# A change to a kernel

A Trainium2 kernel in raw Bass. Each change is traced through the code before it is run; then its result is given, and at the end why.

## The inputs

The reference program's inputs, by name, type and shape:

~~~text
x: float32 [4096, 128]
adj: float32 [4096, 4096]
L0_gnn_W1: float32 [128, 128]
L0_gnn_f1: float32 [4096]
L0_gnn_W2: float32 [128, 128]
L0_gnn_f2: float32 [4096]
L1_gnn_W1: float32 [128, 128]
L1_gnn_W2: float32 [128, 128]
L1_gnn_Wf: float32 [128, 128]
~~~

## The kernel

This version passes the check below.

~~~python
import numpy as np
import concourse.bass as bass
import concourse.mybir as mybir
F32 = mybir.dt.float32
F32R = mybir.dt.float32r
ALU = mybir.AluOpType
ACT = mybir.ActivationFunctionType
P = 128
N = 4096
D = 128
IB = 512
NI = N // IB
RC = IB // P
TC = 2
TW = TC * IB
NT = N // (TC * P)
KEPT = 2
NS = NT - KEPT
LEAD = 3
RING = 7
SPLITS = 4
TANHS = 4
POOL_PASS = 3
POOL_STEPS = (5, 11)
LAST = 4
SHORT = 6
NSHORT = NT // 2
EPS = 1e-5
def build(nc, adj, x_rows, x_cols, weights, filters, identity, out):
    base = nc.sbuf_base
    place = [(base + 31) // 32 * 32]
    def sb(name, free, dtype, at=None):
        if at is None:
            at = place[0]
            place[0] += -(-free * 4 // 32) * 32
        return nc.alloc_sbuf_tensor_at(name, [P, free], dtype, offset=at), at
    v = [[None, None], [None, None]]
    v[0][0], _ = sb("v_even_high", N, F32R)
    v[0][1], _ = sb("v_even_low", N, F32R)
    v[1][0], odd_at = sb("v_odd_high", N, F32R)
    v[1][1], odd_low_at = sb("v_odd_low", N, F32R)
    x_t, _ = sb("x_t", N, F32, odd_at)
    tanh_tiles, _ = sb("tanh_tiles", TANHS * TW, F32, odd_at)
    late_tiles, _ = sb("late_tiles", KEPT * TW, F32, odd_low_at)
    kept, kept_at = sb("kept", NI * KEPT * TW, F32)
    kept_r, _ = sb("kept_r", NI * KEPT * TW, F32R, kept_at)
    KB = KEPT * TW
    H4_HIGH, H4_LOW, H3, RESIDUAL = 0, IB, 2 * IB, 3 * IB
    ring, _ = sb("ring", RING * TW, F32)
    high, _ = sb("high", SPLITS * TW, F32R)
    low, _ = sb("low", SPLITS * TW, F32R)
    h3_high, _ = sb("h3_high", 2 * IB, F32R)
    h3_low, _ = sb("h3_low", 2 * IB, F32R)
    out_t, _ = sb("out_t", IB, F32)
    rows, _ = sb("rows", IB, F32)
    x1_t, _ = sb("x1_t", IB, F32)
    w, _ = sb("w", 5 * D, F32)
    filt, _ = sb("filt", 2 * NI * RC, F32)
    ident, _ = sb("ident", P, F32)
    stats, _ = sb("stats", RC * 6, F32)
    moments, _ = sb("moments", RC * 2, F32)
    variance, _ = sb("variance", RC, F32)
    rstd, _ = sb("rstd", RC, F32)
    power, _ = sb("power", RC, F32)
    minus, _ = sb("minus", RC, F32)
    shift, _ = sb("shift", RC, F32)
    assert place[0] <= nc.sbuf_usable_end, (place[0], nc.sbuf_usable_end)
    acc = nc.alloc_psum_tensor("acc", [P, 2 * IB], F32)
    score = nc.alloc_psum_tensor("score", [P, 2 * TW], F32)
    small = nc.alloc_psum_tensor("small", [P, IB], F32)
    small2 = nc.alloc_psum_tensor("small2", [P, IB], F32)
    sem = {}
    for name in (
        "weights_loaded", "late_loaded", "x_loaded", "stored",
        "tile_used", "rows_ready", "x1t_ready", "h34_ready", "score_ready",
        "high_ready", "out_t_ready", "v_high_ready", "x1t_copied", "h3_copied", "h4_high_ready",
        "h3_high_ready", "tanh_ready", "norm_ready",
        "low_ready", "rows_taken", "v_low_ready", "stats_ready", "stats_seen", "moments_ready", "variance_ready",
        "h4_low_ready", "signed_ready", "last_norm_ready",
        "power_ready", "pool_low_ready", "rstd_ready", "partial_ready", "residual_ready", "h3_low_ready", "shift_ready", "minus_ready",
    ):
        sem[name] = nc.alloc_semaphore(name)
    ring_loaded = [nc.alloc_semaphore(f"ring_loaded{s}") for s in range(RING)]
    xt_loaded = [nc.alloc_semaphore(f"xt_loaded{g}") for g in range(NI)]
    def tile_at(n, short=False):
        if short:
            return KEPT + RING + n if n < NSHORT - 1 else KEPT - 1
        return KEPT + n if n < NS else n - NS
    EARLY_STEPS = tuple(n for n in range(NT) if tile_at(n) not in [tile_at(k, True) for k in range(NSHORT)])
    EARLY_GROUPS = max(tile_at(n) for n in EARLY_STEPS) * TC // RC + 1
    def tile_in(n, block, short=False):
        if n < (NSHORT - 1 if short else NS):
            return ring[:, (n % RING) * TW:(n % RING + 1) * TW]
        return kept[:, bass.ds(block * KB + tile_at(n, short) * TW, TW)]
    def tile_in_last(t):
        if t < NS:
            return ring[:, (t % RING) * TW:(t % RING + 1) * TW]
        return late_tiles[:, (t - NS) * TW:(t - NS + 1) * TW]
    def split_slot(buffer, t):
        return buffer[:, (t % SPLITS) * TW:(t % SPLITS + 1) * TW]
    def tanh_slot(t):
        return tanh_tiles[:, (t % TANHS) * TW:(t % TANHS + 1) * TW]
    def bank(block):
        return acc[:, bass.ds((block % 2) * IB, IB)]
    def early_bank(block):
        return score[:, bass.ds(block * IB - SHORT * IB, IB)]
    def group(buffer, g):
        return buffer[:, bass.ds(g * IB, IB)]
    def kept_part(buffer, block, part):
        return buffer[:, bass.ds(block * KB + part, IB)]
    def chunk(c):
        return slice(c * D, (c + 1) * D)
    def weight(k):
        return w[:, k * D:(k + 1) * D]
    W1, W2, W3, W4, WF = range(5)
    def tiles_before(q, I, short=False):
        if short:
            return I * NSHORT + (NI * NT + SHORT * (NT - NSHORT))
        return I * NT + (q * NI * NT - (NI - SHORT) * (NT - NSHORT) * (q > 1))
    def wait_tile_loaded(eng, q, I, n, short=False):
        if short:
            fills = I + (NI * 2 + SHORT + 1)
        else:
            fills = I * 2 + (q * NI * 2 - (NI - SHORT) * (q > 1) + n // RING + 1)
        eng.wait_ge(ring_loaded[n % RING], fills * 16)
    def pool_steps(q):
        return POOL_STEPS if q == POOL_PASS else ()
    def wait_low(eng, q, I, n, short=False):
        if n < 0 and not short:
            I, n = I - 1, n + NT
            if isinstance(I, int) and I < 0:
                q, I = q - 1, NI - 1
        helped = pool_steps(q)
        if n in helped:
            eng.wait_ge(sem["pool_low_ready"], I * len(helped) + (helped.index(n) + 1))
        else:
            if short:
                before = tiles_before(q, I, True)
            else:
                before = I * (NT - len(helped)) + (tiles_before(q, 0) - NI * len(POOL_STEPS) * (q > POOL_PASS))
            eng.wait_ge(sem["low_ready"], before + (n + 1 - sum(k <= n for k in helped)))
    AHEAD = dict(evacuate=3, transpose=1, take=5, split=6, split_low=7, add=4, stats=5, moments=6,
                 norm=8, transpose2=7, x1t=10, project=9, project_out=12, project2=11, h4_low=13,
                 hf=14, hf_low=15)
    CLOSE = dict(evacuate=1, transpose=2, add=4, stats=5, moments=6, norm=9, transpose2=9, x1t=10,
                 project=10, project_out=11, project2=11, h4_low=11, hf=12, hf_low=12)
    FIRST = dict(evacuate=0, transpose=1, add=2, stats=3, moments=3, norm=5, transpose2=6, x1t=7,
                 project=8, project_out=9, project2=9, h4_low=10, hf=10, hf_low=10)
    FIRST_GROUP = tile_at(0) * TC // RC
    H3_SPLIT = 10
    block = nc.Block()
    block.__enter__()
    @block.sync
    def _(sp):
        def load_tile(row, n, tile):
            nc.sync.dma_start(ring[:, (n % RING) * TW:(n % RING + 1) * TW],
                              adj[bass.ds((row * NT + tile) * P, P), :]).then_inc(ring_loaded[n % RING], 16)
        def wait_slot(q, I, n, short=False):
            if short:
                wait_low(sp, q, I, n - NSHORT, True)
            elif q == 2 and isinstance(I, int) and n < RING:
                wait_low(sp, 1, NI - 1, n, True)
            else:
                wait_low(sp, q, I, n - RING if n >= RING else n - RING - KEPT)
        def load_pair(buffer, offset, row, tile):
            dst = buffer[:, bass.ds(offset, KB)].rearrange("p (t n) -> p t n", t=KEPT)
            src = adj[bass.ds((row * NT + tile) * P, KEPT * P), :].rearrange("(t p) n -> p t n", p=P)
            nc.sync.dma_start(dst, src).then_inc(sem["late_loaded"], 16)
        def load_x(I):
            nc.sync.dma_start(kept_part(kept, I, RESIDUAL),
                              x_rows[bass.ds(I * P, P), :]).then_inc(sem["x_loaded"], 16)
        def store_rows(J):
            sp.wait_ge(sem["norm_ready"], NI + J + 1)
            nc.sync.dma_start(out[bass.ds(J * P, P), :], rows[:, :]).then_inc(sem["stored"], 16)
        sp.sem_inc(sem["stored"], 16)
        nc.sync.dma_start(w[:, :], weights[:, :]).then_inc(sem["weights_loaded"], 16)
        nc.sync.dma_start(filt[:, :], filters[:, :]).then_inc(sem["weights_loaded"], 16)
        nc.sync.dma_start(ident[:, :], identity[:, :]).then_inc(sem["weights_loaded"], 16)
        def load_x_t(g):
            nc.sync.dma_start(x_t[:, g * IB:(g + 1) * IB],
                              x_cols[:, g * IB:(g + 1) * IB]).then_inc(xt_loaded[g], 16)
        load_x_t(FIRST_GROUP)
        for n in range(NS):
            if n >= RING:
                wait_slot(0, 0, n)
            load_tile(0, n, tile_at(n))
            if n + 1 < NI:
                load_x_t((FIRST_GROUP + n + 1) % NI)
            if n == RING:
                load_pair(kept, 0, 0, 0)
        with sp.Fori(1, NI) as I:
            for n in range(NS):
                wait_slot(0, I, n)
                load_tile(I, n, tile_at(n))
                if n == RING:
                    sp.wait_ge(sem["late_loaded"], I * 16)
                    load_pair(kept, I * KB, I, 0)
        for q in range(1, LAST):
            for n in range(NS):
                wait_slot(q, 0, n)
                load_tile(0, n, tile_at(n))
            with sp.Fori(1, SHORT if q == 1 else NI) as I:
                for n in range(NS):
                    wait_slot(q, I, n)
                    load_tile(I, n, tile_at(n))
                    if q == 3 and n == RING:
                        wait_low(sp, 3, I, -1)
                        load_x(I - 1)
            if q == 1:
                with sp.Fori(SHORT, NI) as I:
                    for n in range(NSHORT - 1):
                        wait_slot(q, I, n, True)
                        load_tile(I, n, tile_at(n, True))
        for n in range(NS):
            if n >= RING:
                sp.wait_ge(sem["signed_ready"], n - RING + 1)
            else:
                wait_slot(LAST, 0, n)
            load_tile(0, n, n)
            if n == RING:
                wait_low(sp, LAST, 0, -1)
                load_x(NI - 1)
            if n == RING + 1:
                sp.wait_ge(sem["tile_used"], tiles_before(LAST, 0))
                load_pair(late_tiles, 0, 0, NS)
        with sp.Fori(1, NI) as I:
            for n in range(NS):
                sp.wait_ge(sem["signed_ready"],
                           I * NT + (n - RING + 1 if n >= RING else n - RING + 1 - KEPT))
                load_tile(I, n, n)
                if n == RING + 1:
                    sp.wait_ge(sem["signed_ready"], I * NT)
                    load_pair(late_tiles, 0, I, NS)
                if n == NS - 2:
                    store_rows(I - 1)
        sp.wait_ge(sem["last_norm_ready"], 1)
        nc.sync.dma_start(out[(NI - 1) * P:NI * P, :], rows[:, :]).then_inc(sem["stored"], 16)
        sp.wait_ge(sem["stored"], (NI + 1) * 16)
    @block.tensor
    def _(pe):
        def project_x(k):
            g = (FIRST_GROUP + k) % NI
            pe.wait_ge(xt_loaded[g], 16)
            if k:
                pe.wait_ge(sem["v_low_ready"], k)
            for c in range(RC):
                last = nc.tensor.matmul(small[:, chunk(c)], lhsT=x_t[:, g * IB + c * P:g * IB + (c + 1) * P],
                                        rhs=weight(W1), start=True, stop=True)
            last.then_inc(sem["rows_ready"], 1)
        def add_tile(operand, total, n, tile, begin, end):
            for c in range(TC):
                J = tile * TC + c
                v_high, v_low = (v[operand][half][:, J * D:(J + 1) * D] for half in (0, 1))
                a_high, a_low = (split_slot(buf, n)[:, c * IB:(c + 1) * IB] for buf in (high, low))
                nc.tensor.matmul(total, lhsT=v_high, rhs=a_high, start=begin and c == 0, stop=False)
                nc.tensor.matmul(total, lhsT=v_high, rhs=a_low, start=False, stop=False)
                last = nc.tensor.matmul(total, lhsT=v_low, rhs=a_high, start=False,
                                        stop=end and c == TC - 1)
            return last
        def product(q, I, n):
            wait_low(pe, q, I, n)
            tile = n if q == LAST else tile_at(n)
            last = add_tile(q % 2, bank(I), n, tile, n == 0, n == NT - 1)
            last.then_inc(sem["tile_used"], 1)
        def product_and_early(I, n):
            wait_low(pe, 0, I, n)
            last = add_tile(0, bank(I), n, tile_at(n), n == 0, n == NT - 1)
            if n in EARLY_STEPS:
                last = add_tile(1, early_bank(I), n, tile_at(n), n == 0, False)
            last.then_inc(sem["tile_used"], 1)
        def short_product(I, n):
            wait_low(pe, 1, I, n, True)
            last = add_tile(1, early_bank(I), n, tile_at(n, True), False, n == NSHORT - 1)
            last.then_inc(sem["tile_used"], 1)
        def transposed_rows(q, J):
            pe.wait_ge(sem["out_t_ready"], J + (q * NI + 1))
            if q < LAST:
                pe.wait_ge(sem["rows_taken"], J + NI * (q + 1))
            if q == 3:
                if not (isinstance(J, int) and J == 0):
                    pe.wait_ge(sem["v_low_ready"], J + NI * LAST)
            if q == LAST:
                pe.wait_ge(sem["rows_taken"], J + NI * (q + 1))
                pe.wait_ge(sem["v_low_ready"], NI * (LAST + 1))
            for c in range(RC):
                if q == 1:
                    last = nc.tensor.matmul(small[:, chunk(c)], lhsT=out_t[:, c * P:(c + 1) * P],
                                            rhs=weight(W2), start=True, stop=True)
                else:
                    last = nc.tensor.transpose(small[:, chunk(c)], out_t[:, c * P:(c + 1) * P], ident[:, :])
            last.then_inc(sem["rows_ready"], 1)
        def transposed_x1(J):
            pe.wait_ge(sem["norm_ready"], J + 1)
            for c in range(RC):
                last = nc.tensor.transpose(small2[:, c * P:(c + 1) * P], rows[:, chunk(c)], ident[:, :])
            last.then_inc(sem["x1t_ready"], 1)
        def scores_operands(J):
            pe.wait_ge(sem["x1t_copied"], J + 1)
            nc.tensor.matmul(small[:, :], lhsT=weight(W3), rhs=x1_t[:, :], start=True, stop=True)
            nc.tensor.matmul(small2[:, :], lhsT=weight(W4), rhs=x1_t[:, :],
                             start=True, stop=True).then_inc(sem["h34_ready"], 1)
        def value_rows(J):
            pe.wait_ge(sem["h3_copied"], J + 1)
            for c in range(RC):
                last = nc.tensor.matmul(small[:, chunk(c)], lhsT=x1_t[:, c * P:(c + 1) * P],
                                        rhs=weight(WF), start=True, stop=True)
            last.then_inc(sem["rows_ready"], 1)
        def epilogue(q, J, t, at):
            if t == at["transpose"]:
                transposed_rows(q, J)
            if q == 3 and t == at["transpose2"]:
                transposed_x1(J)
            if q == 3 and t == at["project"]:
                scores_operands(J)
            if q == 3 and t == at["project2"]:
                value_rows(J)
        def scores(I, t):
            if not (isinstance(I, int) and I == 0 and t < 2):
                pe.wait_ge(sem["tanh_ready"], I * NT + (t - 1))
            for c in range(TC):
                J = t * TC + c
                g, r = J // RC, J % RC
                at = g * KB + r * P
                h4_high = kept_r[:, at + H4_HIGH:at + H4_HIGH + P]
                h4_low = kept_r[:, at + H4_LOW:at + H4_LOW + P]
                z = score[:, (t % 2) * TW + c * IB:(t % 2) * TW + (c + 1) * IB]
                b_high, b_low = (buf[:, bass.ds((I % 2) * IB, IB)] for buf in (h3_high, h3_low))
                nc.tensor.matmul(z, lhsT=h4_high, rhs=b_high, start=True, stop=False)
                nc.tensor.matmul(z, lhsT=h4_high, rhs=b_low, start=False, stop=False)
                last = nc.tensor.matmul(z, lhsT=h4_low, rhs=b_high, start=False, stop=True)
            last.then_inc(sem["score_ready"], 1)
        pe.wait_ge(sem["weights_loaded"], 3 * 16)
        project_x(0)
        for n in range(NT):
            if n % TC == 0:
                if n // TC + 1 < NI:
                    project_x(n // TC + 1)
                pe.wait_ge(sem["v_low_ready"], n // TC + 1)
            product(0, 0, n)
        with pe.Fori(0, SHORT - 1) as J:
            for n in range(NT):
                product(0, J + 1, n)
                epilogue(0, J, n, AHEAD)
        pe.wait_ge(sem["v_low_ready"], NI + EARLY_GROUPS)
        with pe.Fori(SHORT - 1, NI - 1) as J:
            for n in range(NT):
                product_and_early(J + 1, n)
                epilogue(0, J, n, AHEAD)
        for q in range(1, LAST):
            for n in range(NT):
                if n < NS and n % TC == 0:
                    pe.wait_ge(sem["v_low_ready"], q * NI + FIRST_GROUP + n // TC + 1)
                product(q, 0, n)
                epilogue(q - 1, NI - 1, n, AHEAD)
            with pe.Fori(0, (SHORT if q == 1 else NI) - 1) as J:
                for n in range(NT):
                    product(q, J + 1, n)
                    epilogue(q, J, n, AHEAD)
            if q == 1:
                with pe.Fori(SHORT - 1, NI - 1) as J:
                    for n in range(NSHORT):
                        short_product(J + 1, n)
                        epilogue(q, J, n, AHEAD)
        pe.wait_ge(sem["h3_low_ready"], 1)
        for t in range(LEAD):
            scores(0, t)
        for t in range(NT - LEAD):
            if (t + LEAD) % TC == 0:
                pe.wait_ge(sem["h4_low_ready"], (t + LEAD) // TC + 1)
            scores(0, t + LEAD)
            if t % TC == 0:
                pe.wait_ge(sem["v_low_ready"], LAST * NI + t // TC + 1)
            product(LAST, 0, t)
            epilogue(3, NI - 1, t, FIRST)
        with pe.Fori(0, NI - 1) as J:
            pe.wait_ge(sem["h3_low_ready"], J + 2)
            pe.wait_ge(sem["v_low_ready"], (LAST + 1) * NI)
            for t in range(LEAD):
                scores(J + 1, t)
                product(LAST, J, NT - LEAD + t)
            for t in range(NT - LEAD):
                scores(J + 1, t + LEAD)
                product(LAST, J + 1, t)
                epilogue(LAST, J, t, CLOSE)
        for t in range(NT - LEAD, NT):
            product(LAST, NI - 1, t)
        transposed_rows(LAST, NI - 1)
    @block.scalar
    def _(act):
        def split_high(q, I, n, short=False):
            if q == LAST:
                act.wait_ge(sem["signed_ready"], I * NT + (n + 1))
                src = tanh_slot(n)
            else:
                if n < (NSHORT - 1 if short else NS):
                    wait_tile_loaded(act, q, I, n, short)
                elif q == 0 and n == NS:
                    act.wait_ge(sem["late_loaded"], (I + 1) * 16)
                src = tile_in(n, I, short)
            if not (q == 0 and isinstance(I, int) and n < SPLITS):
                act.wait_ge(sem["tile_used"],
                            tiles_before(q, I, short) + (n + 1 - SPLITS))
            nc.scalar.copy(split_slot(high, n), src).then_inc(sem["high_ready"], 1)
        def tanh_of(I, t):
            act.wait_ge(sem["score_ready"], I * NT + (t + 1))
            if not (isinstance(I, int) and I == 0 and t < TANHS):
                wait_low(act, LAST, I, t - TANHS)
            nc.scalar.activation(tanh_slot(t), score[:, (t % 2) * TW:(t % 2 + 1) * TW], ACT.Tanh,
                                 scale=-0.5).then_inc(sem["tanh_ready"], 1)
        def evacuate(q, J, short=False):
            act.wait_ge(sem["tile_used"], tiles_before(q, J, short) + (NSHORT if short else NT))
            if not (q == 0 and isinstance(J, int) and J == 0):
                act.wait_ge(sem["rows_ready"],
                            {3: J * 2 + (NI + q * NI), LAST: J + (NI + q * NI + NI)}.get(q, J + (NI + q * NI)))
            func = ACT.Relu if q == 1 else ACT.Copy
            nc.scalar.activation(out_t[:, :], early_bank(J) if short else bank(J), func).then_inc(sem["out_t_ready"], 1)
        def operand_high(q, J):
            if q == 1:
                act.wait_ge(sem["rows_ready"], J + (NI + q * NI + 1))
                src = small[:, :]
            else:
                act.wait_ge(sem["rows_taken"], J + (NI + q * NI + 1))
                src = rows[:, :]
            nc.scalar.copy(group(v[(q + 1) % 2][0], J), src).then_inc(sem["v_high_ready"], 1)
        def norm(q, J):
            n = J + (NI if q == LAST else 0)
            act.wait_ge(sem["shift_ready"], n + 1)
            for c in range(RC):
                last = nc.scalar.activation(rows[:, chunk(c)], rows[:, chunk(c)], ACT.Identity,
                                            bias=shift[:, c:c + 1], scale=rstd[:, c:c + 1])
            last.then_inc(sem["norm_ready"], 1)
        def copy_x1t(J):
            act.wait_ge(sem["x1t_ready"], J + 1)
            nc.scalar.copy(x1_t[:, :], small2[:, :]).then_inc(sem["x1t_copied"], 1)
        def copy_h34(J):
            act.wait_ge(sem["h34_ready"], J + 1)
            nc.scalar.copy(kept_part(kept, J, H3), small[:, :]).then_inc(sem["h3_copied"], 1)
            nc.scalar.copy(kept_part(kept_r, J, H4_HIGH), small2[:, :]).then_inc(sem["h4_high_ready"], 1)
        def hf_high(J):
            act.wait_ge(sem["rows_ready"], (J + 1) * 2 + LAST * NI)
            nc.scalar.copy(group(v[0][0], J), small[:, :]).then_inc(sem["v_high_ready"], 1)
        def h3_split(I, parity):
            nc.scalar.copy(h3_high[:, bass.ds(parity * IB, IB)],
                           kept_part(kept, I, H3)).then_inc(sem["h3_high_ready"], 1)
        def epilogue(q, J, t, at, short=False):
            if t == at["evacuate"]:
                evacuate(q, J, short)
            if q < 3 and t == (at["take"] if q == 1 else at["split"]):
                operand_high(q, J)
            if q >= 3 and t == at["norm"]:
                norm(q, J)
            if q == 3 and t == at["x1t"]:
                copy_x1t(J)
            if q == 3 and t == at["project_out"]:
                copy_h34(J)
            if q == 3 and t == at["hf"]:
                hf_high(J)
        for n in range(NT):
            if n % TC == 0:
                k = n // TC
                act.wait_ge(sem["rows_ready"], k + 1)
                nc.scalar.copy(group(v[0][0], (FIRST_GROUP + k) % NI), small[:, :]).then_inc(
                    sem["v_high_ready"], 1)
            split_high(0, 0, n)
        for q in range(LAST):
            if q:
                for n in range(NT):
                    split_high(q, 0, n)
                    epilogue(q - 1, NI - 1, n, AHEAD, q == 2)
            with act.Fori(0, (SHORT if q == 1 else NI) - 1) as J:
                for n in range(NT):
                    split_high(q, J + 1, n)
                    epilogue(q, J, n, AHEAD)
            if q == 1:
                for J in range(SHORT - 1, NI - 1):
                    for n in range(NSHORT):
                        split_high(q, J + 1, n, True)
                        epilogue(q, J, n, AHEAD, J >= SHORT)
        act.wait_ge(sem["h3_copied"], 1)
        h3_split(0, 0)
        act.wait_ge(sem["tile_used"], tiles_before(LAST, 0))
        tanh_of(0, 0)
        for t in range(NT - 1):
            tanh_of(0, t + 1)
            split_high(LAST, 0, t)
            epilogue(3, NI - 1, t, FIRST)
            if t == H3_SPLIT:
                act.wait_ge(sem["h3_copied"], 2)
                h3_split(1, 1)
        with act.Fori(0, NI - 1) as J:
            tanh_of(J + 1, 0)
            split_high(LAST, J, NT - 1)
            for t in range(NT - 1):
                tanh_of(J + 1, t + 1)
                split_high(LAST, J + 1, t)
                epilogue(LAST, J, t, CLOSE)
                if t == H3_SPLIT:
                    h3_split((J + 2) % NI, J % 2)
        split_high(LAST, NI - 1, NT - 1)
        evacuate(LAST, NI - 1)
    @block.vector
    def _(dve):
        def split_low(q, I, n, short=False):
            if n in pool_steps(q):
                return
            dve.wait_ge(sem["high_ready"], tiles_before(q, I, short) + (n + 1))
            src = tanh_slot(n) if q == LAST else tile_in(n, I, short)
            nc.vector.tensor_tensor(split_slot(low, n), src, split_slot(high, n),
                                    ALU.subtract).then_inc(sem["low_ready"], 1)
        def signed(I, t):
            if t < NS:
                wait_tile_loaded(dve, LAST, I, t)
            elif t == NS:
                dve.wait_ge(sem["late_loaded"], (I + (NI + 1)) * 16)
            dve.wait_ge(sem["tanh_ready"], I * NT + (t + 1))
            nc.vector.tensor_tensor(tanh_slot(t), tanh_slot(t), tile_in_last(t),
                                    ALU.mult).then_inc(sem["signed_ready"], 1)
        def scale_rows(q, J):
            dve.wait_ge(sem["rows_ready"], J + (NI + q * NI + 1))
            if not (q == 0 and isinstance(J, int) and J == 0):
                dve.wait_ge(sem["v_high_ready"], J + NI * (q + 1))
            f = filt[:, bass.ds(J * RC + (q // 2) * NI * RC, RC)]
            nc.vector.tensor_tensor(rows[:, :].rearrange("p (c d) -> p c d", c=RC),
                                    small[:, :].rearrange("p (c d) -> p c d", c=RC),
                                    f.rearrange("p (c o) -> p c o", o=1).to_broadcast([P, RC, D]),
                                    ALU.mult).then_inc(sem["rows_taken"], 1)
        def operand_low(q, J):
            dve.wait_ge(sem["v_high_ready"], J + (NI * (q + 1) + 1))
            if q in (0, 2):
                dve.wait_ge(sem["rows_taken"], J + (NI + q * NI + 1))
            src = small if q in (1, 3) else rows
            last = nc.vector.tensor_tensor(group(v[(q + 1) % 2][1], J), src[:, :],
                                           group(v[(q + 1) % 2][0], J), ALU.subtract)
            last.then_inc(sem["v_low_ready"], 1)
            if q == 1:
                dve.wait_ge(sem["v_low_ready"], J + (NI * (q + 1) + 1))
                dve.sem_inc(sem["rows_taken"], 1)
        def add_residual(q, J):
            if q == LAST:
                dve.wait_ge(sem["rows_ready"], J + (NI + q * NI + NI + 1))
                dve.wait_ge(sem["residual_ready"], NI + 1)
                dve.wait_ge(sem["stored"], (J + 1) * 16)
            else:
                dve.wait_ge(sem["rows_ready"], J * 2 + (NI + q * NI + 1))
                dve.wait_ge(sem["x_loaded"], (J + 1) * 16)
                dve.wait_ge(sem["residual_ready"], J + 1)
            nc.vector.tensor_tensor(rows[:, :], small[:, :], kept_part(kept, J, RESIDUAL),
                                    ALU.add).then_inc(sem["rows_taken"], 1)
        def row_stats(q, J):
            dve.wait_ge(sem["rows_taken"], J + (NI + q * NI + 1))
            for c in range(RC):
                last = nc.vector.bn_stats(stats[:, c * 6:(c + 1) * 6], rows[:, chunk(c)])
            last.then_inc(sem["stats_ready"], 1)
        def row_moments(q, J):
            n = J + (NI if q == LAST else 0)
            dve.wait_ge(sem["stats_ready"], n + 1)
            dve.sem_inc(sem["stats_seen"], 1)
            for c in range(RC):
                last = nc.vector.bn_aggr(moments[:, c * 2:(c + 1) * 2], stats[:, c * 6:(c + 1) * 6])
            last.then_inc(sem["moments_ready"], 1)
            dve.wait_ge(sem["moments_ready"], n + 1)
            nc.vector.tensor_scalar(variance[:, :].rearrange("p (c o) -> p c o", o=1),
                                    moments[:, :].rearrange("p (c o) -> p c o", o=2)[:, :, 1:2],
                                    EPS, None, ALU.add).then_inc(sem["variance_ready"], 1)
        def norm_last():
            dve.wait_ge(sem["rstd_ready"], 2 * NI)
            for c in range(RC):
                last = nc.vector.tensor_scalar(rows[:, chunk(c)], rows[:, chunk(c)],
                                               moments[:, c * 2:c * 2 + 1], rstd[:, c:c + 1],
                                               ALU.subtract, ALU.mult)
            last.then_inc(sem["last_norm_ready"], 1)
        def h4_low(J):
            dve.wait_ge(sem["h4_high_ready"], J + 1)
            nc.vector.tensor_tensor(kept_part(kept_r, J, H4_LOW), small2[:, :],
                                    kept_part(kept_r, J, H4_HIGH),
                                    ALU.subtract).then_inc(sem["h4_low_ready"], 1)
        def epilogue(q, J, t, at):
            if q in (0, 2) and t == at["take"]:
                scale_rows(q, J)
            if q in (0, 2) and t == at["split_low"]:
                operand_low(q, J)
            if q == 1 and t == at["split"]:
                operand_low(q, J)
            if q >= 3 and t == at["add"]:
                add_residual(q, J)
            if q >= 3 and t == at["stats"]:
                row_stats(q, J)
            if q >= 3 and t == at["moments"]:
                row_moments(q, J)
            if q == 3 and t == at["h4_low"]:
                h4_low(J)
            if q == 3 and t == at["hf_low"]:
                operand_low(q, J)
        for n in range(NT):
            if n % TC == 0:
                k = n // TC
                g = (FIRST_GROUP + k) % NI
                dve.wait_ge(sem["v_high_ready"], k + 1)
                nc.vector.tensor_tensor(group(v[0][1], g), small[:, :], group(v[0][0], g),
                                        ALU.subtract).then_inc(sem["v_low_ready"], 1)
            split_low(0, 0, n)
        dve.wait_ge(sem["v_low_ready"], NI)
        dve.sem_inc(sem["rows_taken"], NI)
        for q in range(LAST):
            if q:
                for n in range(NT):
                    split_low(q, 0, n)
                    epilogue(q - 1, NI - 1, n, AHEAD)
            with dve.Fori(0, (SHORT if q == 1 else NI) - 1) as J:
                for n in range(NT):
                    split_low(q, J + 1, n)
                    epilogue(q, J, n, AHEAD)
            if q == 1:
                with dve.Fori(SHORT - 1, NI - 1) as J:
                    for n in range(NSHORT):
                        split_low(q, J + 1, n, True)
                        epilogue(q, J, n, AHEAD)
        signed(0, 0)
        for t in range(NT - 1):
            signed(0, t + 1)
            split_low(LAST, 0, t)
            epilogue(3, NI - 1, t, FIRST)
        with dve.Fori(0, NI - 1) as J:
            signed(J + 1, 0)
            split_low(LAST, J, NT - 1)
            for t in range(NT - 1):
                signed(J + 1, t + 1)
                split_low(LAST, J + 1, t)
                epilogue(LAST, J, t, CLOSE)
        split_low(LAST, NI - 1, NT - 1)
        add_residual(LAST, NI - 1)
        row_stats(LAST, NI - 1)
        row_moments(LAST, NI - 1)
        norm_last()
    @block.gpsimd
    def _(pool):
        def split_low(q, I, n):
            pool.wait_ge(sem["high_ready"], tiles_before(q, I) + (n + 1))
            nc.gpsimd.tensor_tensor(split_slot(low, n), tile_in(n, I), split_slot(high, n),
                                    ALU.subtract).then_inc(sem["pool_low_ready"], 1)
        def inverse_deviation(n):
            pool.wait_ge(sem["variance_ready"], n)
            nc.gpsimd.tensor_tensor(rstd[:, :], variance[:, :], power[:, :],
                                    ALU.pow).then_inc(sem["rstd_ready"], 1)
        def minus_mean():
            means = moments[:, :].rearrange("p (c o) -> p c o", o=2)[:, :, 0:1]
            nc.gpsimd.tensor_tensor(shift[:, :].rearrange("p (c o) -> p c o", o=1), means,
                                    minus[:, :].rearrange("p (c o) -> p c o", o=1),
                                    ALU.mult).then_inc(sem["minus_ready"], 1)
        def shift_of(n):
            inverse_deviation(n)
            minus_mean()
            pool.wait_ge(sem["rstd_ready"], n)
            pool.wait_ge(sem["minus_ready"], n)
            nc.gpsimd.tensor_tensor(shift[:, :], shift[:, :], rstd[:, :],
                                    ALU.mult).then_inc(sem["shift_ready"], 1)
        def h3_split(I, parity, count):
            pool.wait_ge(sem["h3_high_ready"], count)
            nc.gpsimd.tensor_tensor(h3_low[:, bass.ds(parity * IB, IB)], kept_part(kept, I, H3),
                                    h3_high[:, bass.ds(parity * IB, IB)],
                                    ALU.subtract).then_inc(sem["h3_low_ready"], 1)
        def residual(J):
            pool.wait_ge(sem["v_low_ready"], J + (LAST * NI + 1))
            place = kept_part(kept, J, RESIDUAL)
            nc.gpsimd.tensor_tensor(place, rows[:, :], group(v[0][0], J),
                                    ALU.add).then_inc(sem["partial_ready"], 1)
            pool.wait_ge(sem["partial_ready"], J + 1)
            nc.gpsimd.tensor_tensor(place, place, group(v[0][1], J),
                                    ALU.add).then_inc(sem["residual_ready"], 1)
        nc.gpsimd.memset(power[:, :], -0.5).then_inc(sem["power_ready"], 1)
        nc.gpsimd.memset(minus[:, :], -1.0).then_inc(sem["power_ready"], 1)
        pool.wait_ge(sem["power_ready"], 2)
        pool.sem_inc(sem["residual_ready"], 1)
        for n in POOL_STEPS:
            split_low(3, 0, n)
        with pool.Fori(0, NI - 1) as J:
            split_low(3, J + 1, POOL_STEPS[0])
            shift_of(J + 1)
            split_low(3, J + 1, POOL_STEPS[1])
            residual(J)
        h3_split(0, 0, 1)
        shift_of(NI)
        h3_split(1, 1, 2)
        residual(NI - 1)
        with pool.Fori(0, NI - 1) as J:
            shift_of(J + (NI + 1))
            h3_split((J + 2) % NI, J % 2, J + 3)
        inverse_deviation(2 * NI)
    block.__exit__(None, None, None)
def kernel(x, adj, L0_gnn_W1, L0_gnn_f1, L0_gnn_W2, L0_gnn_f2, L1_gnn_W1, L1_gnn_W2, L1_gnn_Wf):
    import concourse.bacc as bacc
    from concourse.bass_utils import run_bass_kernel_spmd
    x, adj = np.asarray(x), np.asarray(adj)
    tiles = adj.reshape(NI, IB, NT, TC, P).transpose(0, 2, 4, 3, 1).reshape(NI * NT * P, TW)
    arrays = {
        "adj": tiles,
        "x_rows": x.reshape(NI, RC, P, D).transpose(0, 2, 1, 3).reshape(NI * P, IB),
        "x_cols": x.T,
        "weights": np.concatenate([np.asarray(L0_gnn_W1), np.asarray(L0_gnn_W2), np.asarray(L1_gnn_W1).T,
                                   np.asarray(L1_gnn_W2).T, np.asarray(L1_gnn_Wf).T], axis=1),
        "filters": np.concatenate([np.asarray(f).reshape(N // P, P).T for f in (L0_gnn_f1, L0_gnn_f2)], axis=1),
        "identity": np.eye(P, dtype=np.float32),
    }
    arrays = {k: np.ascontiguousarray(a) for k, a in arrays.items()}
    nc = bacc.Bacc("TRN2", target_bir_lowering=False, num_devices=1)
    handles = {k: nc.dram_tensor(k, a.shape, F32, kind="ExternalInput").ap() for k, a in arrays.items()}
    out = nc.dram_tensor("out", (NI * P, IB), F32, kind="ExternalOutput").ap()
    build(nc, handles["adj"], handles["x_rows"], handles["x_cols"], handles["weights"],
          handles["filters"], handles["identity"], out)
    result = run_bass_kernel_spmd(nc, [arrays], core_ids=[0])
    got = result.results[0]["out"]
    return got.reshape(NI, P, RC, D).transpose(0, 2, 1, 3).reshape(N, D)
~~~

## The check

Each version is built for the chip and then run in the instruction-level simulator with its race detector on. The run must end, and the outputs must be finite and agree with the reference within bounds. A version can fail by a data race, a semaphore race, a deadlock, NaN or inf, wrong values, a read of memory that it has not written, or a refusal by the build. The simulator fills memory that was never written with NaN and refuses most reads of bytes that still belong to an earlier tile.

## Change 1, to the kernel above

~~~diff
--- before.py
+++ after.py
@@ -144,8 +144,8 @@
                  hf=14, hf_low=15)
     CLOSE = dict(evacuate=1, transpose=2, add=4, stats=5, moments=6, norm=9, transpose2=9, x1t=10,
                  project=10, project_out=11, project2=11, h4_low=11, hf=12, hf_low=12)
-    FIRST = dict(evacuate=0, transpose=1, add=2, stats=3, moments=3, norm=5, transpose2=6, x1t=7,
-                 project=8, project_out=9, project2=9, h4_low=10, hf=10, hf_low=10)
+    FIRST = dict(evacuate=-1, transpose=-1, add=-1, stats=0, moments=0, norm=2, transpose2=3, x1t=4,
+                 project=4, project_out=5, project2=6, h4_low=6, hf=7, hf_low=7)
     FIRST_GROUP = tile_at(0) * TC // RC
     H3_SPLIT = 10
     block = nc.Block()
@@ -217,7 +217,7 @@
             else:
                 wait_slot(LAST, 0, n)
             load_tile(0, n, n)
-            if n == RING:
+            if n == RING - 1:
                 wait_low(sp, LAST, 0, -1)
                 load_x(NI - 1)
             if n == RING + 1:
@@ -364,6 +364,8 @@
         pe.wait_ge(sem["h3_low_ready"], 1)
         for t in range(LEAD):
             scores(0, t)
+            if t == 0:
+                epilogue(3, NI - 1, -1, FIRST)
         for t in range(NT - LEAD):
             if (t + LEAD) % TC == 0:
                 pe.wait_ge(sem["h4_low_ready"], (t + LEAD) // TC + 1)
@@ -479,6 +481,7 @@
         act.wait_ge(sem["h3_copied"], 1)
         h3_split(0, 0)
         act.wait_ge(sem["tile_used"], tiles_before(LAST, 0))
+        epilogue(3, NI - 1, -1, FIRST)
         tanh_of(0, 0)
         for t in range(NT - 1):
             tanh_of(0, t + 1)
@@ -615,6 +618,7 @@
                     for n in range(NSHORT):
                         split_low(q, J + 1, n, True)
                         epilogue(q, J, n, AHEAD)
+        epilogue(3, NI - 1, -1, FIRST)
         signed(0, 0)
         for t in range(NT - 1):
             signed(0, t + 1)
@@ -673,12 +677,16 @@
         pool.sem_inc(sem["residual_ready"], 1)
         for n in POOL_STEPS:
             split_low(3, 0, n)
-        with pool.Fori(0, NI - 1) as J:
+        with pool.Fori(0, NI - 2) as J:
             split_low(3, J + 1, POOL_STEPS[0])
             shift_of(J + 1)
             split_low(3, J + 1, POOL_STEPS[1])
             residual(J)
+        split_low(3, NI - 1, POOL_STEPS[0])
+        shift_of(NI - 1)
+        split_low(3, NI - 1, POOL_STEPS[1])
         h3_split(0, 0, 1)
+        residual(NI - 2)
         shift_of(NI)
         h3_split(1, 1, 2)
         residual(NI - 1)
~~~

### Trace

1. The diff in order.
- `FIRST`: steps of the pass-3 epilogue for block 7 move earlier. evacuate, transpose and add become -1, stats/moments 0, norm 2, transpose2 3, x1t 4, project 4, project_out 5, project2/h4_low 6, hf/hf_low 7. Touches `out_t`, `small`, `small2`, `rows`, `x1_t`, `kept` block 7, `v[0]` group 7.
- SP: `load_x(NI - 1)` moves from n=7 to n=6 (`x_loaded`).
- PE: `epilogue(3, 7, -1, FIRST)` after `scores(0, 0)`.
- Scalar: the same call before `tanh_of(0, 0)`.
- Vector: the same call before `signed(0, 0)`.
- Pool: the loop is cut to J=0..5, J=6 is peeled, and `residual(6)` goes behind `h3_split(0, 0, 1)`.

2. Constants: NI=8, NT=16, NS=14, RING=7, LEAD=3. `tiles_before(3,0)` = 384-16 = 368, `tiles_before(3,7)` = 480, `tiles_before(4,0)` = 512-16 = 496.

3. Which branches fire at t=-1? On PE only `transposed_rows(3,7)`, on Scalar only `evacuate(3,7)`, on Vector only `add_residual(3,7)`. Every `AHEAD` and `CLOSE` loop has t>=0, so nothing is doubled. Each of the other `FIRST` values lies in 0..7, inside `range(NT - 1)` on Scalar and Vector and `range(13)` on PE, so each step runs once.

4. Evacuate(3,7). It waits `tile_used` 480+16 = 496 and `rows_ready` 14+32 = 46. Rows_ready totals: 8 from `project_x`, 8 each for passes 0, 1, 2 gives 32, then two per block for J=0..6 gives 46. So PE's read of `out_t` for block 6 is complete. It reads `bank(7)`, the second acc bank. PE at that time writes only score and small, until `product(LAST,0,0)` writes the first acc bank. Block 1 of the last pass writes the second bank only after PE has waited `out_t_ready` 32. No bank collision.

5. transposed_rows(3,7). Waits: `out_t_ready` 7+25 = 32; `rows_taken` 7+32 = 39; `v_low_ready` 7+32 = 39. Rows_taken: 8 at the start, 24 from passes 0 to 2, 7 from pass 3 = 39. V_low: 32+7 = 39, the last from `operand_low(3,6)` at n=15 on Vector, which comes before its new add. Both are reachable, and 39 covers the last reader of `small` for block 6 and the `h4_low(6)` read of `small2`. It then gives rows_ready 47.

6. add_residual(3,7) waits `rows_ready` 47, `x_loaded` 128 and `residual_ready` 8. Can x_loaded arrive? `signed(0,0)` is now behind this wait, and SP at n=7 waits `signed_ready` 1. With the old position this would have closed a cycle. The new `if n == RING - 1` issues the load before that wait. SP at n=6 first passes `wait_slot`, which resolves to n=13 of pass 3 block 7, then `wait_low(LAST,0,-1)`, which becomes q=3, I=7, n=15: 98+368+14 = low_ready 480. Vector has issued all of those before its epilogue call. No cycle.

7. Does load_x(7) overwrite bytes in use? It writes `kept` block 7 at 1536..2047, the second half of kept tile 1, read at n=15. Low_ready 480 means Vector's read has ended, and that subtraction waited on Scalar's copy of the same tile. Vector's wait for `x_loaded` 112 in block 6's add was at n=4 of block 7, before 480, so the shared semaphore cannot fill that earlier wait falsely.

8. Pool. The loop covers J=0..5: splits for blocks 1..6, `shift_of` 1..6, `residual` 0..5. Peeled: splits for block 7, `shift_of(7)`, then `h3_split(0,0,1)`, `residual(6)`, `shift_of(8)`. All counts match: pool_low 14+2 = 16, residual_ready 1+7 = 8 after residual(6). `partial_ready` goes on to 7 in order.

9. Is there a circle through h3_split(0,0,1)? It needs `h3_high_ready` 1 from Scalar, which copies once its pass-3 loop ends, before its wait on 496. That loop needs Pool's splits 5 and 11 of block 7 and shift_of(7), all issued before. PE needs h3_low 1 for `scores(0,0)`, then the transpose, then Vector's add. Residual(6) waits on another engine only for v_low 39, already on its way. The chain is acyclic.

10. Did PE lean on residual(6) coming before h3_low to order `kept_r` writes? Scores 0..2 read groups 0 and 1 with no h4_low wait. PE's own `v_low_ready` 38 in `transposed_rows(3,6)` follows h4_low(0) to h4_low(5) on Vector, closing groups 0 and 1. `h3_low` and `h3_high` are own buffers, and parity 0 has no earlier reader.

11. `rows`: residual(6) reads block 6's rows on Pool. The new add overwrites them only after residual_ready 8. Scalar's norm(6) and PE's transposed_x1(6) ended before rows_ready 47, since PE waited norm_ready 7 and matmuls complete in program order.

12. Stats and moments at t=0: `row_stats` waits rows_taken 40, `row_moments` waits stats_ready 8. Are block 6's moments, variance and rstd still being read? shift_ready 7, then norm(6), PE and rows_ready 47 precede them, so Pool's reads ended. shift_of(8) waits variance 8, which follows the same chain, so norm(6)'s scale and shift reads are over too.

13. Walk of the first block.
- Scalar t=2: tanh(3), split(2), norm waits shift_ready 8. Pool needs residual(6), then variance 8 from Vector t=0: reachable, since Vector t=0 needs only tanh(1) and high(0).
- PE t=3: `scores(0,6)` waits tanh_ready 5, given by Scalar t=3 before its epilogue; product 3; norm_ready 8. Writes `small2`, free by step 5.
- Scalar t=4: x1t_ready 8 from PE t=3; `x1_t`'s old reader value_rows(6) ended by rows_ready 46.
- PE t=4: scores(7) needs tanh 6, issued by Scalar t=4 before copy_x1t; product 4 likewise; then x1t_copied 8. Small's reader, the add, is ordered through norm_ready 8.
- Scalar t=5: h34_ready 8, copies H3 and H4 high to kept block 7, whose tiles were consumed by Vector before its add.
- PE t=6: h3_copied 8, writes `small`, rows_ready 48. Vector t=6: h4_high_ready 8, reads `small2`, which PE leaves alone.
- Scalar t=7: waits 16+32 = 48. tanh(8) before it needs score 9 (PE t=5) and low 4. Vector t=7: v_high 40, then v_low 40.

14. Later consumers. PE at t=11 waits h4_low 8, given at Vector t=6. v_low waits reach 39 at t=12, and the J loop waits 40. Pool's h3_split(1,1,2) comes from Scalar t=10 (h3_copied 2, long met); residual(7) follows it and gives residual_ready 9 before the LAST add of block 0 needs 9. Evacuate(LAST,0) waits rows_ready 48, reached at t=6.

15. Late tiles: SP at n=8 still waits tile_used 496 before writing over `v_odd_low`; `tanh_tiles` over `v_odd_high` still comes after Scalar's 496 wait. The added epilogue sits after that wait, so neither alias is weakened.

16. Weighing: no fault was found. The riskiest new access is the early `rows` and `kept` use by add_residual(3,7). It is closed by its waits on `residual_ready` J+1 = 8 and `x_loaded` 128, with the load moved ahead of the signed_ready wait at n=7. The forecast is a pass.

Verdict before the run: it passes the check (chance of passing: 93 in 100).

### Result

The version passed the check.

## Why change 1 passed

A near version deadlocked:

~~~text
DeadlockException: Deadlock detected!
simulate(): machine quiescent with 19 timeline(s) still parked — deadlock:
  Core 0: SP waits for DVE, DVE waits for SP.
  The program has branches, so an instruction said to be still to come may never run.
  Core 0: SP is stuck at I-1057 (DMACopy, kernel.py:156): signed_ready (Sem126) is 0 and must be >= 1. DVE I-5333 (TensorTensor, kernel.py:519) would add 1, but comes 3 instructions after I-5329, where DVE is stuck; 31 more instructions would add to it.
  Core 0: DVE is stuck at I-5329 (EventSemaphore, just before kernel.py
~~~

From that version to this one:

~~~diff
--- before.py
+++ after.py
@@ -218,5 +218,5 @@
                 wait_slot(LAST, 0, n)
             load_tile(0, n, n)
-            if n == RING:
+            if n == RING - 1:
                 wait_low(sp, LAST, 0, -1)
                 load_x(NI - 1)
~~~

`add_residual(3, 7)` now runs on Vector before `signed(0, 0)` and waits for `x_loaded` (7+1)*16 = 128. The loads issued in the pass-3 loop are `load_x(0)` to `load_x(6)`, which reach only 112. The eighth is `load_x(NI - 1)` in SP's last-pass prologue.

The place that could break is its position. At n = 7, SP waits `signed_ready` 1 before loading. `if n == RING - 1:` issues the x load at n = 6, where `wait_slot(LAST, 0, n)` and `wait_low(sp, LAST, 0, -1)` need only pass-3 splits, `low_ready` 480 for the latter. Vector issues those before its add, so no wait closes a circle.

In the near version the line is `if n == RING:`. The message has SP stuck at a `DMACopy` with `signed_ready` 0, required 1. Vector is stuck at an EventSemaphore shortly before the instruction that would add it, likely the `x_loaded` 128 wait; the message is cut off there. `load_x` stood behind the DMA that waited for `signed(0, 0)`. The deciding rule comes from the code's order on two queues and is confirmed by the message.

Moving the load is also safe for memory: `low_ready` 480 shows that kept tile 1 of block 7, whose second half it overwrites, was last read at n = 15.

On a chip. No chip run of this version is shown, and a pass in the simulator leaves that open.

The trace in hindsight. The forecast was right. Step 6 decided it: it named the cycle of the old position and recounted 480 and 128 correctly. Step 7 closed the overwrite.

Step 13 has one false part: "Vector t=0 needs only tanh(1) and high(0)". `signed(0, 1)` also waits for `ring_loaded[1]`, and `row_stats` and `row_moments` wait for `rows_taken` 40 and `stats_ready` 8. Those are met by earlier work, so the conclusion stands.

The pass settles the doubts on Pool's order in steps 8 and 9 and on the early reuse of `rows`, `small` and `small2` in steps 5, 11 and 13 for the simulator only.

To carry over. When a consumer's wait is moved ahead of the instruction that frees another queue, find that wait's producer on the other queue and check that it is issued before that queue's first wait on the consumer's later work; then check that the moved DMA's destination is already free.
